# A change to a kernel

A Trainium2 kernel in raw Bass. Each change is traced through the code before it is run; then its result is given, and at the end why.

## The inputs

From the reference program:

~~~python
kernel_name = 'mk_adaln_d2_jaxref_r8_2d658a'
~~~

The reference program's inputs, by name, type and shape:

~~~text
L0_attn_x: float32 [2, 512, 256]
L0_attn_W_rvk: float32 [768, 256]
L0_attn_W_out: float32 [256, 256]
L0_attn_time_decay: float32 [256]
L0_attn_time_first: float32 [256]
L0_ffn_w_router: float32 [256, 32]
L0_ffn_corr_bias: float32 [32]
L0_ffn_gate_w: float32 [32, 256, 176]
L0_ffn_up_w: float32 [32, 256, 176]
L0_ffn_down_w: float32 [32, 176, 256]
L0_ffn_sh_gate_w: float32 [256, 352]
L0_ffn_sh_up_w: float32 [256, 352]
L0_ffn_sh_down_w: float32 [352, 256]
L0_c: float32 [2, 256]
L0_wmod: float32 [256, 1536]
L1_attn_w1: float32 [320, 256]
L1_attn_b1: float32 [320]
L1_attn_conv_w: float32 [320, 320, 4]
L1_attn_conv_b: float32 [320]
L1_attn_wa: float32 [320, 320]
L1_attn_ba: float32 [320]
L1_attn_wx: float32 [320, 320]
L1_attn_bx: float32 [320]
L1_attn_lam: float32 [320]
L1_attn_w2: float32 [256, 320]
L1_attn_b2: float32 [256]
L1_ffn_W1: float32 [1024, 256]
L1_ffn_W2: float32 [256, 1024]
L1_ffn_W3: float32 [1024, 256]
L1_c: float32 [2, 256]
L1_wmod: float32 [256, 1536]
~~~

## The kernel

This version passes the check below. Parts that the changes do not touch are left out, as marked.

~~~python
from contextlib import ExitStack
import numpy as np
import concourse.bass as bass
from concourse import mybir
F32 = mybir.dt.float32
F32R = mybir.dt.float32r
F16 = mybir.dt.float16
BF16 = mybir.dt.bfloat16
I32 = mybir.dt.int32
U32 = mybir.dt.uint32
ALU = mybir.AluOpType
ACT = mybir.ActivationFunctionType
AX = mybir.AxisListType
P = 128
B = 2
S = 512
C = 256
CT = C // P
NT = B * S // P
TB = S // P
# ... lines 21 to 24 left out
TOPK = 6
# ... lines 26 to 36 left out
R = 320
RT = 3
R_ROWS = [P, P, R - 2 * P]
TAPS = 4
PAD = 3
SW = S + 2 * PAD
CONV_K = [(i, 2 * k) for i in range(2) for k in range(TAPS)] + [(2, 0), (2, 4)]
H = 1024
HT = H // P
GATE_ORDER = ((3, 4), (0, 1, 2)), ((0, 1, 2), (3, 4))
GATE_PASSES = (0, 0, (0, 1)), (1, 0, (0, 1)), (0, 1, (0, 1)), (0, 0, (2,)), (1, 0, (2,))
EPS = 1e-5
BIG = 3.0e38
NONE = -1.0e30
START = -1.0e38
(P_TD, P_TF, P_B1, P_CB, P_BA, P_BX, P_LAM, P_C0, P_C1, P_TOK, P_J, P_ZERO) = (
    0, 2, 4, 7, 10, 13, 17, 20, 24, 28, 36, 37)
P_COLS = 40
K_ID, K_TRI, K_HAD, K_IOTA, K_THR = 0, P, 2 * P, 3 * P, 4 * P
K_COLS = 4 * P + G
SA, CA, GA, SB, CB, GB = range(6)
# ... lines 58 to 63 stand in the diff
RVK_COUNT = [{i: 3 * CT * b + RVK_ORDER[b].index((c, i)) + 1 for i in range(3)} for b in range(B) for c in range(CT)]
def two_layers(nc, x_in, small, consts, wmod0, wmod1, w_rvk, w_out, w_router, corr_bias,
               w_gu, w_dn, w_shgu, w_shdn, w_1, w_conv, w_gates, w_2, w_f13, w_f2, out):
    mod_dram = nc.dram_tensor("mod_dram", (B, 6 * C), F32, kind="Internal").ap()
    modg_dram = nc.dram_tensor("modg_dram", (B, C), F32, kind="Internal").ap()
    h2_dram = nc.dram_tensor("h2_dram", (B * S, C), F32, kind="Internal").ap()
    x1_dram = nc.dram_tensor("x1_dram", (P, NT * C), F32, kind="Internal").ap()
    y_dram = nc.dram_tensor("y_dram", ((TOPK + 1) * B * S, C), F32, kind="Internal").ap()
    with ExitStack() as ctx:
        def sb(name, shape, dt=F32):
            return ctx.enter_context(nc.sbuf_tensor(name, shape, dt))
        def sb_at(name, shape):
            at = -(-nc.sbuf_base // 32) * 32
            return sb(name, shape), at
        def rounded(name, at, *shape):
            return nc.alloc_sbuf_tensor_at(name, [P, *shape], F32R, offset=at)[(slice(None),) * (1 + len(shape))]
        def sem(name):
            return ctx.enter_context(nc.semaphore(name))
        bank = [ctx.enter_context(nc.psum_tensor(f"bank{i}", [P, 512], F32)) for i in range(8)]
# ... lines 83 to 191 left out
        YG = 4
# ... lines 193 to 199 left out
        fhw, fhl = [tiles(v[:, 0:HT * S], HT) for v in conv_mem]
        fhh = tiles(conv_mem[1][:, HT * S:2 * HT * S], HT)
# ... lines 202 to 207 left out
        X2 = take1(NT * C).rearrange("p (t c) -> p t c", t=NT)
        w2w, w2l, w2h = parts("w2", RT * C, RT)
        gatew, gatel, gateh = parts("gate", RT * 2 * R, RT)
        f2w, f2l = [tiles(v, HT) for v in take1(HT * C, "f2l")]
        f2t, f2h = [tiles(v, HT) for v in take1(HT * C, "f2h")]
# ... lines 213 to 218 left out
        yg_w = [m[0] if i < 2 else m for i, m in enumerate(yg_mem)]
        yg = [tiles(m, TOPK) for m in yg_w]
        rS, iS, aS, a2 = [tiles(m[:, 0:RT * S], RT) for m in yg_w]
# ... lines 222 to 228 left out
        tmp1 = [tile_mem[:, i * S:(i + 1) * S] for i in (2, 3)]
        w1h = rounded("w1h", tile_mem_at + 4 * 4 * S, CT, R)
        ga1 = tile_mem[:, 4 * S + CT * R:4 * S + CT * R + B * C].rearrange("p (b n) -> p b n", b=B)
        gb1 = gb0
# ... lines 233 to 246 left out
        wm1_in, w1_in, conv_in, gate_in, w2_in, f13_in, f2_in, out_out = [sem(n) for n in (
            "wm1_in", "w1_in", "conv_in", "gate_in", "w2_in", "f13_in", "f2_in", "out_out")]
        act_step, dve_step, pool_step = sem("act_step"), sem("dve_step"), sem("pool_step")
# ... lines 250 to 263 left out
            "gbraw_ready", "garaw_ready", "gacol_ready", "wt_ready", "wgT_done")]
        yT_ready = sem("yT_ready")
        proj_done = sem("proj_done")
        wg_ready, half_done = sem("wg_ready"), sem("half_done")
        x_done = sem("x_done")
        logit_done, score_ready = sem("logit_done"), sem("score_ready")
        mask_ready, rank_done = sem("mask_ready"), sem("rank_done")
        ej_ready, ejT_done, eoff_ready = sem("ej_ready"), sem("ejT_done"), sem("eoff_ready")
        onehot_ready, onehot_used = sem("onehot_ready"), sem("onehot_used")
        onehot_j_ready = sem("onehot_j_ready")
        tile_token_ready = sem("tile_token_ready")
# ... lines 275 to 280 stand in the diff
        comb_done = sem("comb_done")
        w1_done, h1_ready, conv_done = sem("w1_done"), sem("h1_ready"), sem("conv_done")
        gates_done, gates_ready, a_ready, a2_ready, mult_ready, hs_ready = [sem(n) for n in (
            "gates_done", "gates_ready", "a_ready", "a2_ready", "mult_ready", "hs_ready")]
        had_done, had_ready, f2_ready = sem("had_done"), sem("had_ready"), sem("f2_ready")
        mhalf_ready, sp_ready, pads_ready, ix_ready, a2min_ready = [sem(n) for n in (
            "mhalf_ready", "sp_ready", "pads_ready", "ix_ready", "a2min_ready")]
        hT_whole, h1_whole, hc_whole = sem("hT_whole"), sem("h1_whole"), sem("hc_whole")
        (w1_high, w1_low, conv_high, conv_low, gate_high, gate_low, w2_high, w2_low, f13_high, f13_low,
         f2_high, f2_low, hT_low, h1_low, hc_high, hc_low, hs_high, hs_low, fhid_high, fhid_low) = [sem(n) for n in (
             "w1_high", "w1_low", "conv_high", "conv_low", "gate_high", "gate_low", "w2_high", "w2_low",
             "f13_high", "f13_low", "f2_high", "f2_low", "hT_low", "h1_low", "hc_high", "hc_low",
             "hs_high", "hs_low", "fhid_high", "fhid_low")]
        ones_ready = sem("ones_ready")
        fps_done, fsil_ready, fhid_ready = sem("fps_done"), sem("fsil_ready"), sem("fhid_ready")
        def counter(eng, s):
            n = [0]
            def step(ins):
                ins.then_inc(s, 1)
                n[0] += 1
                return n[0]
            def settle(k=None):
                eng.wait_ge(s, n[0] if k is None else k)
# ... lines 304 to 309 left out
        def _(sp_):
# ... lines 311 to 333 left out
            for b in range(B):
                sp_.dma_start(gb0[:, b, :], modg_dram[b:b + 1, :].to_broadcast([P, C])).then_inc(modB_in[0], 16)
# ... lines 336 to 342 left out
            for b in range(B):
                sp_.wait_ge(x_done, b + 1)
# ... lines 345 to 357 left out
            for b in range(B):
                half = slice(b * TB * C, (b + 1) * TB * C)
                sp_.dma_start(X2.rearrange("p t c -> p (t c)")[:, half], x1_dram[:, half]).then_inc(x1_in, 16)
            def pick(t):
                src = y_dram.rearrange("(k t p) c -> t p k c", k=TOPK + 1, p=P)[t, :, 1:TOPK + 1, :]
                sp_.dma_start(yg[t % YG], src).then_inc(yg_in[t % YG], 16)
# ... lines 364 to 367 left out
            for k in range(0, HT, 4):
                sp_.dma_start(f2w[:, k:k + 4, :], w_f2[:, k:k + 4, :]).then_inc(f2_in, 16)
# ... lines 370 to 374 left out
            for b in range(B):
                src = mod_dram[b:b + 1, GA * C:(GA + 1) * C].to_broadcast([P, C])
                sp_.dma_start(ga1[:, b, :], src).then_inc(modB_in[1], 16)
            for i in range(RT):
                sp_.dma_start(gatew[:, i, :], w_gates[:, i, :]).then_inc(gate_in, 16)
            sp_.wait_ge(comb_done, NT)
            for b in range(B):
                src = mod_dram[b:b + 1, GB * C:(GB + 1) * C].to_broadcast([P, C])
                sp_.dma_start(gb1[:, b, :], src).then_inc(modB_in[1], 16)
            for k in range(CT):
# ... lines 385 to 394 stand in the diff
                for _ in range(n):
                    pe.matmul(dst, ident, ident, start=True, stop=True)
            def mod_columns(chunks):
                for n in chunks:
                    for j in range(CT * n, CT * (n + 1)):
                        for k in range(CT):
                            mm = pe.matmul(bank[COL_BANK][:, B * j:B * (j + 1)], wm0[:, k, j * P:(j + 1) * P],
                                           silc[:, B * k:B * (k + 1)], start=(k == 0), stop=(k == CT - 1))
                mm.then_inc(modT_done, 1)
            def gate_row(n):
# ... lines 405 to 423 left out
            def mod_cols(chunks, row, rows, at=5):
                pe.wait_ge(modrow_ready, rows)
                for n in chunks:
                    for h in range(CT):
                        j = CT * n + h
                        mm = pe.transpose(bank[at][:, B * j:B * (j + 1)], row[:, j * P:(j + 1) * P], ident[0:B, 0:B])
                mm.then_inc(modT_done, 1)
            def transposes(n, b, wait_free, banks=(0, 1)):
# ... lines 432 to 434 left out
                for c in range(CT):
                    for t in range(TB):
                        mm = pe.transpose(bank[banks[c]][:, t * P:(t + 1) * P], norm[:, b * TB + t, c * P:(c + 1) * P], ident)
# ... lines 438 to 444 left out
            def preload_x(b, banks):
                for t in range(TB):
                    pe.matmul(bank[banks[t // 2]][:, (t % 2) * C:(t % 2 + 1) * C], ident, X[:, b * TB + t, :],
                              start=(t % 2 == 0), stop=False, skip_group_check=True)
            def project(b, banks):
                for t in range(TB):
                    for k in range(CT):
                        mm = pe.matmul(bank[banks[t // 2]][:, (t % 2) * C:(t % 2 + 1) * C],
# ... lines 453 to 456 left out
                mm.then_inc(proj_done, 1)
# ... lines 458 to 499 left out
            for b in range(B):
                transposes(B + b, b, (x_done, b) if b else None, LN2_BANKS[b])
# ... lines 502 to 517 left out
            def shared_out(b, banks, ts):
                for t in ts:
                    for k in range(SHT):
                        mm = pe.matmul(bank[banks[t // 2]][:, (t % 2) * C:(t % 2 + 1) * C],
                                       sh_hid[0:SH_ROWS[k], k, t * P:(t + 1) * P], shdn[0:SH_ROWS[k], k, :],
                                       start=(k == 0), stop=(k == SHT - 1))
                if ts[-1] == TB - 1:
                    mm.then_inc(shy_done, 1)
            pe.wait_ge(sh_in, 32)
            pe.wait_ge(x_done, B)
# ... lines 528 to 629 left out
            for h in range(HT):
                mm = pe.matmul(bank[(6, 7, 2, 3)[h // 2]][:, (h % 2) * C:(h % 2 + 1) * C],
                               con[:, K_HAD:K_HAD + P], f2w[:, h, :], start=True, stop=True)
                if h % 2:
                    mm.then_inc(had_done, 1)
            def products(*groups):
                for i, (wi, xi) in enumerate(((0, 0), (1, 0), (0, 1))):
                    for dst, w, x, w_first, waits, done in groups:
                        for k, pair in enumerate(zip(w[wi], x[xi])):
                            for at, signal, count in waits.get(i, ()):
                                if at == k:
                                    pe.wait_ge(signal, count)
                            lhs, rhs = pair if w_first else pair[::-1]
                            mm = pe.matmul(dst, lhs, rhs, start=(i == 0 and k == 0), stop=(i == 2 and k == len(w[0]) - 1),
                                           skip_group_check=len(groups) > 1)
                        if i == 2 and done is not None:
                            mm.then_inc(done, 1)
            def both(h, l, get):
                return get(h), get(l)
            def hidden1(b):
# ... lines 650 to 653 left out
                waits = {0: [(k, hT_ready, CT * (4 + b) + k + 1) for k in range(CT)], 1: [(0, w1_low, 1)],
                         2: [(k, hT_low, CT * b + k + 1) for k in range(CT)]}
                products(*[(bank[2 + m][0:R_ROWS[m], :],
                            both(w1h, w1l, lambda v: [v[:, k, m * P:m * P + R_ROWS[m]] for k in range(CT)]),
                            both(xh, xl, lambda v: [v[:, k, :] for k in range(CT)]),
                            True, waits if m == 0 else {}, w1_done) for m in range(RT)])
            def conv(b, ms):
                pe.wait_ge(conv_high, 1)
                for m in ms:
                    if b and m == 1:
                        pe.wait_ge(gates_ready, 2 * RT)
                    waits = {0: [(k, h1_ready, RT * b + i + 1) for k, (i, o) in enumerate(CONV_K) if o == 0],
                             1: [(0, conv_low, 1)],
                             2: [(k, h1_low, RT * b + i + 1) for k, (i, o) in enumerate(CONV_K) if o == 0]}
                    products((bank[(7, 5, 6)[m]][0:R_ROWS[m], :],
                              both(convh, convl, lambda v: [v[:, k, m * P:m * P + R_ROWS[m]] for k in range(len(CONV_K))]),
                              both(h1h, h1l, lambda v: [v[i][:, o:o + S] for i, o in CONV_K]),
                              True, waits if m == ms[0] else {}, conv_done))
            def gates(b):
                pe.wait_ge(gate_high, 1)
                waits = {(0, 0): [(hc_high, RT * b + 1)], (0, 1): [(hc_high, RT * b + 2)],
# ... lines 675 to 677 left out
                for i, ms in enumerate(GATE_ORDER[b]):
                    if b == 0 and i:
                        pe.wait_ge(h1_whole, 2 * RT)
                    if b and i:
                        pe.wait_ge(hc_whole, RT * 2)
                    for p, (w, x, ks) in enumerate(GATE_PASSES):
                        for m in ms:
                            for k in ks:
                                if i == 0 and m == ms[0]:
                                    for signal, count in waits[p, k]:
                                        pe.wait_ge(signal, count)
                                mm = pe.matmul(bank[2 + m][:, :], (gateh, gatel)[w][:, k, m * P:(m + 1) * P],
                                               (hch, hcl)[x][:, k, :], start=(p == 0 and k == 0), stop=(p == 4),
# ... lines 691 to 710 stand in the diff
                    n = HT * b + pair[-1]
                    if n >= 3:
                        pe.wait_ge(fhid_ready, n - 2)
                    waits = {0: [(0, f13_high, CT)] + [(k, hT_ready, CT * (6 + b) + k + 1) for k in range(CT)],
                             1: [(0, f13_low, CT)], 2: [(k, hT_low, CT * (2 + b) + k + 1) for k in range(CT)]}
# ... lines 716 to 747 stand in the diff
            act.wait_ge(par_in, 32)
            act.activation(silc[:, :], par[:, P_C0:P_C0 + 8], ACT.Silu).then_inc(silc_ready, 1)
            step(act.activation(wneg[:, :], par[:, P_TD:P_TD + CT], ACT.Exp))
            settle()
            step(act.activation(wneg[:, :], wneg[:, :], ACT.Copy, scale=-1.0))
            def modulated(n, b, layer, sh, sc, banks=(0, 1)):
                if n in (0, 2, 4):
                    act.wait_ge(modcol_ready, n // 2 + 1)
                if layer == 1:
                    for dst, done in (([xh[:, c, :] for c in range(CT)], hT_ready),
                                      ([xw[:, c, :] for c in range(CT)], hT_whole)):
                        for c in range(CT):
                            if done is hT_ready:
                                act.wait_ge(normT_done, CT * n + c + 1)
                            act.activation(dst[c], bank[banks[c]][:, :], ACT.Identity,
# ... lines 763 to 765 left out
                for c in range(CT):
                    act.wait_ge(normT_done, CT * n + c + 1)
                    dst = hT[:, c, b * S:(b + 1) * S]
                    act.activation(dst, bank[banks[c]][:, :], ACT.Identity, bias=modcol[:, layer, CT * sh + c, b:b + 1],
# ... lines 770 to 794 left out
            def late_columns():
                act.wait_ge(modT_done, 2)
                src = bank[COL_BANK]
                w = CT * B
                act.activation(gb_raw, src[0:B, 256:256 + C], ACT.Copy).then_inc(gbraw_ready, 1)
                act.activation(gacol[:, 0, :], src[:, w * GA:w * (GA + 1)], ACT.Copy).then_inc(garaw_ready, 1)
                dst = modcol[:, 0, :, :].rearrange("p j b -> p (j b)")
                act.activation(dst[:, w * SB:w * (SB + 1)], src[:, w * SB:w * (SB + 1)], ACT.Copy)
                act.activation(dst[:, w * CB:w * (CB + 1)], src[:, w * CB:w * (CB + 1)], ACT.Identity, bias=1.0)\
# ... lines 804 to 839 left out
            for sh, sc in ((SA, CA), (SB, CB)):
                w = CT * B
                dst = modcol[:, 1, :, :].rearrange("p j b -> p (j b)")
                act.activation(dst[:, w * sh:w * (sh + 1)], bank[4][:, w * sh:w * (sh + 1)], ACT.Copy)
                ins = act.activation(dst[:, w * sc:w * (sc + 1)], bank[4][:, w * sc:w * (sc + 1)], ACT.Identity, bias=1.0)
            ins.then_inc(modcol_ready, 1)
            def keep_x(b):
# ... lines 847 to 850 left out
                ins.then_inc(x_done, 1)
# ... lines 852 to 878 left out
            def shared_copy(b, banks):
# ... lines 880 to 882 left out
                for h in range(2):
                    dst = shared_y[:, b * TB + 2 * h:b * TB + 2 * h + 2, :].rearrange("p t c -> p (t c)")
                    ins = act.activation(dst, bank[banks[h]][:, :], ACT.Copy)
# ... lines 886 to 927 left out
            for i, k in enumerate((6, 7, 2, 3)):
                act.wait_ge(had_done, i + 1)
                act.activation(f2t[:, 2 * i:2 * i + 2, :].rearrange("p h c -> p (h c)"), bank[k][:, :], ACT.Copy)\
                   .then_inc(had_ready, 1)
            def recur_hidden(b):
                if b:
                    act.wait_ge(conv_done, RT)
                for dst, done in ((h1h, h1_ready), (h1w, h1_whole)):
                    for m in range(RT):
# ... lines 937 to 939 left out
                        places = [dst[m][0:n, PAD:PAD + S]]
                        if m == 2:
                            places.append(dst[m][64:128, PAD - 2:PAD - 2 + S])
# ... lines 943 to 955 left out
            def gate_sigmoids(b):
                if b:
                    act.wait_ge(proj_done, 3)
# ... lines 959 to 961 left out
                outs = ((rS[:, 0, :], 0, P_BA, 0), (rS[:, 1, :], 1, P_BA + 1, 0),
                        (iS[:, 0, :], 2, P_BX, 0), (iS[:, 1, :], 3, P_BX + 1, 0),
                        (rS[0:64, 2, :], 4, P_BA + 2, 0), (iS[0:64, 2, :], 4, P_BX + 2, 64))
                for dst, m, k, p0 in sorted(outs, key=lambda v: order.index(v[1])):
                    act.wait_ge(gates_done, 5 * b + order.index(m) + 1)
                    n = dst.shape[0]
                    act.activation(dst, bank[2 + m][p0:p0 + n, :], ACT.Sigmoid, bias=par[p0:p0 + n, k:k + 1])\
                       .then_inc(gates_ready, 1)
            def decays(b):
                act.wait_ge(gates_ready, 2 * RT * (b + 1))
                act.wait_ge(sp_ready, 1)
                for dst, row, done in ((a2, 5, a2_ready), (aS, 4, a_ready)):
                    for m in range(RT):
                        n = R_ROWS[m]
                        act.activation(dst[0:n, m, :], rS[0:n, m, :], ACT.Exp, scale=sp[0:n, row, m:m + 1]).then_inc(done, 1)
            def roots(b):
                act.wait_ge(a2min_ready, 2 * (b + 1))
                for v in (a2[:, 0:2, :], a2[0:64, 2, :]):
                    act.activation(v, v, ACT.Sqrt, bias=1.0, scale=-1.0).then_inc(mult_ready, 1)
            def recur_high(b):
                for m in range(RT):
                    n = R_ROWS[m]
                    act.wait_ge(hs_ready, RT * b + m + 1)
                    act.activation(hsh[0:n, m, :], iS[0:n, m, :], ACT.Copy).then_inc(hs_high, 1)
            def ffn_high(b, h):
                n = HT * b + h
                act.wait_ge(fhid_ready, n + 1)
                act.activation(fhh[:, h, :], fhw[:, h, :], ACT.Copy).then_inc(fhid_high, 1)
            def ffn_silu(b, extra=None):
                for h in range(HT):
                    n = HT * b + h
                    act.wait_ge(fps_done, 2 * n + 1)
                    if n >= 2:
                        act.wait_ge(fhid_ready, n - 1)
                    act.activation(fsil[n % 2], bank[2 + 2 * (n % 3)][:, :], ACT.Silu).then_inc(fsil_ready, 1)
                    if b and h == 1:
                        act.wait_ge(proj_done, 5)
                    if h:
                        ffn_high(b, h - 1)
                    if extra:
                        extra(h)
                ffn_high(b, HT - 1)
# ... lines 1004 to 1008 left out
            conv_out(0)
            modulated(5, 1, 1, SA, CA)
            recur_hidden(1)
            for k in range(CT):
                weight_high(f13h[:, k, :], f13w[:, k, :], (f13_in, 16 * 2 * CT), f13_high)
            gate_sigmoids(0)
            decays(0)
            roots(0)
            recur_high(0)
            conv_out(1)
# ... lines 1019 to 1025 stand in the diff
        def _(pool):
            step, settle = counter(pool, pool_step)
            def inverse_root(n):
                ts = slice((n % B) * TB, (n % B + 1) * TB)
                pool.wait_ge(ve_ready, n + 1)
                if n == 0:
                    pool.wait_ge(mhalf_ready, 1)
                pool.tensor_tensor(rstd[:, ts], ve[:, ts], mhalf[:, ts], ALU.pow).then_inc(rstd_ready, 1)
            for n in range(B):
                inverse_root(n)
            for n in range(B, 2 * B):
# ... lines 1037 to 1071 left out
            for v in h1l + h1h:
                for cols in (slice(0, PAD), slice(PAD - 2 + S, SW)):
                    ins = pool.tensor_copy(v[:, cols], zero.to_broadcast([P, cols.stop - cols.start]))
# ... lines 1075 to 1079 left out
        def _(dve):
# ... lines 1081 to 1096 left out
            step(ts_(didx[:, :], didx[:, :], par[:, P_J:P_J + 1], None, ALU.add))
            def mod_cols(layer, pairs, n):
                dve.wait_ge(modT_done, n + 1)
                for sh, sc in pairs:
                    w = CT * B
                    dst = modcol[:, layer, :, :].rearrange("p j b -> p (j b)")
                    dve.tensor_copy(dst[:, w * sh:w * (sh + 1)], bank[5][:, w * sh:w * (sh + 1)])
                    ins = ts_(dst[:, w * sc:w * (sc + 1)], bank[5][:, w * sc:w * (sc + 1)], 1.0, None, ALU.add)
                ins.then_inc(modcol_ready, 1)
            def gate_floor(g, sign, size, done=None):
                step(stt(size, g, -1.0, g, ALU.mult, ALU.max))
                settle()
                ts_(sign, g, 0.0, 2.0, ALU.is_ge, ALU.mult)
                step(ts_(size, size, 0.25, None, ALU.max))
                settle()
                if done is None:
                    return step(stt(g, sign, -1.0, size, ALU.add, ALU.mult))
                stt(size, sign, -1.0, size, ALU.add, ALU.mult).then_inc(done, 1)
            def norm_stats(t, src):
                step(dve.bn_stats(out=stats[:, t, :], in_=src(t)))
# ... lines 1117 to 1121 left out
            def x2(t):
                return X2[:, t, :]
            def sum_stats(b):
                for t in range(TB):
                    if t % 2 == 0:
                        dve.wait_ge((half_done, proj_done)[t // 2], b + 1)
                    norm_stats(b * TB + t, x_sum)
            def variance(n, src, stats_done=False):
                b = n % B
                tiles = range(b * TB, (b + 1) * TB)
                if not stats_done:
                    for t in tiles:
                        norm_stats(t, src)
# ... lines 1135 to 1138 left out
                ts_(ve[:, b * TB:(b + 1) * TB], mv[:, b * TB:(b + 1) * TB, 1], EPS, None, ALU.add).then_inc(ve_ready, 1)
            def normalise(n, src):
# ... lines 1141 to 1143 left out
                for t in range((n % B) * TB, (n % B + 1) * TB):
                    ins = ts_(norm[:, t, :], src(t), mv[:, t, 0:1], rstd[:, t:t + 1], ALU.subtract, ALU.mult)
                ins.then_inc(norm_ready, 1)
            def layer_norm(n, src, stats_done=False):
                variance(n, src, stats_done)
                normalise(n, src)
            def residual(x, b, gate, done, free, tmp, banks=(0, 1)):
                dve.wait_ge(proj_done, done)
                g = gate.unsqueeze(1).to_broadcast([P, 2, C])
                for h in range(2):
                    step(tt(tmp[h].rearrange("p (t c) -> p t c", t=2),
                            bank[banks[h]][:, :].rearrange("p (t c) -> p t c", t=2), g, ALU.mult))
                settle()
                for h in range(2):
                    v = x[:, b * TB + 2 * h:b * TB + 2 * h + 2, :]
                    ins = tt(v, v, tmp[h].rearrange("p (t c) -> p t c", t=2), ALU.add)
                ins.then_inc(x_done, 1)
                dve.wait_ge(x_done, free)
            def exponents(u):
# ... lines 1163 to 1169 left out
                step(dve.tensor_tensor_scan(O[:, 1:S + 1], wneg[:, c:c + 1].to_broadcast([P, S]), k, START,
                                            ALU.add, ALU.max))
# ... lines 1172 to 1174 left out
                stt(mz[u % 2], k, par[:, P_TF + c:P_TF + c + 1], O[:, 0:S], ALU.add, ALU.subtract)\
                    .then_inc(exparg_ready, 1)
            def sums(u):
# ... lines 1178 to 1181 left out
                weighted = step(tt(Bv, a2_, v, ALU.mult))
                step(dve.tensor_tensor_scan(Q[:, 1:S + 1], a1, a2_, 0.0, ALU.mult, ALU.add))
                settle(weighted)
                step(dve.tensor_tensor_scan(PP[:, 1:S + 1], a1, Bv, 0.0, ALU.mult, ALU.add))
                dve.wait_ge(exp_ready, 4 * u + 4)
                settle()
                step(tt(a2_, r, PP[:, 0:S], ALU.mult))
                step(tt(r, r, Q[:, 0:S], ALU.mult))
                settle()
                tt(r, r, m, ALU.add).then_inc(den_ready, 1)
                tt(m, m, v, ALU.mult).then_inc(v_used, 1)
                dve.wait_ge(v_used, u + 1)
                step(tt(a2_, a2_, m, ALU.add))
            def outputs(u):
# ... lines 1196 to 1198 left out
                step(tt(r, r, inv, ALU.mult))
                settle()
                step(stt(inv, r, -2.0, inv, ALU.add, ALU.mult))
                dve.wait_ge(sig_ready, u + 1)
                step(tt(num, num, sig[u % 2], ALU.mult))
                settle()
                dve.wait_ge(rvk_done, 3 * CT * (b + 1))
                stt(hT[:, c, b * S:(b + 1) * S], num, -1.0, inv, ALU.mult, ALU.mult).then_inc(yT_ready, 1)
# ... lines 1207 to 1230 left out
            def choose(b):
                dve.wait_ge(score_ready, b + 1)
                ts = slice(b * TB, (b + 1) * TB)
                step(tt(sfc[:, ts, :], scores[:, ts, :], cbias[:, :].unsqueeze(1).to_broadcast([P, TB, E]), ALU.add))
                settle()
                f4 = sfc[:, ts, :].rearrange("p t (g a b) -> p (t g a) b", g=G, a=2)
                fl = lambda v: v[:, ts].rearrange("p t g a -> p (t g a)")
# ... lines 1238 to 1240 left out
                tt(m1[:, ts], hi2[:, ts, :, 0], hi2[:, ts, :, 1], ALU.max)
                tt(m2[:, ts], hi2[:, ts, :, 0], hi2[:, ts, :, 1], ALU.min)
                step(tt(m3[:, ts], lo2[:, ts, :, 0], lo2[:, ts, :, 1], ALU.max))
                settle()
                step(tt(m2[:, ts], m2[:, ts], m3[:, ts], ALU.max))
                settle()
                step(tt(gsx[:, ts, 0:G], m1[:, ts], m2[:, ts], ALU.add))
# ... lines 1248 to 1255 left out
                step(ts_(gmask[:, ts], grep[:, ts, 0:G], -0.5 * BIG, None, ALU.is_lt))
                settle()
                step(ts_(gpen[:, ts], gmask[:, ts], -1.0, -NONE, ALU.add, ALU.mult))
                f3 = sfc[:, ts, :].rearrange("p t (g a) -> p t g a", g=G)
                bc = lambda v: v[:, ts].unsqueeze(3).to_broadcast([P, TB, G, EG])
                x3 = sfx[:, ts, 0:E].rearrange("p t (g a) -> p t g a", g=G)
                step(tt(x3, f3, bc(gmask), ALU.mult))
                settle()
                step(tt(x3, x3, bc(gpen), ALU.add))
# ... lines 1265 to 1271 left out
                step(ts_(mask[:, ts, :], srep[:, ts, 0:E], -0.5 * BIG, None, ALU.is_lt))
                settle()
                dve.tensor_copy(mask16[:, ts, :], mask[:, ts, :]).then_inc(mask_ready, 1)
# ... lines 1275 to 1280 left out
            def shared_hidden(b, ms):
                for m in ms:
# ... lines 1283 to 1286 left out
                    tt(sh_hid[0:k, m, :], sh_sil[0:k, :], bank[3 + 2 * m][0:k, :], ALU.mult).then_inc(shhid_ready, 1)
# ... lines 1288 to 1290 left out
            step(tt(cmp8[:, :, :], bank[1][:, 0:E].unsqueeze(2).to_broadcast([P, E, G]),
                    con[:, K_THR:K_THR + G].unsqueeze(1).to_broadcast([P, E, G]), ALU.is_gt))
            settle()
            step(dve.tensor_reduce(ntile[:, :], cmp8[:, :, :], AX.X, ALU.add))
            settle()
            step(dve.tensor_tensor_scan(incl[:, :], onesE[:, :], ntile[:, :], 0.0, ALU.mult, ALU.add))
            settle()
            step(ts_(last_quad[:, :], incl[0:1, E - 1:E], -1.0, None, ALU.add))
# ... lines 1299 to 1302 left out
            step(ts_(base[:, :], base[:, :], float(P), 1.0, ALU.mult, ALU.add))
            dve.tensor_reduce(ej[:, :], ejcmp[:, :], AX.X, ALU.add).then_inc(ej_ready, 1)
            settle()
            shared_hidden(0, range(1, 2))
            step(tt(pos[:, :, :], bank[0][:, 0:NT * E].rearrange("p (t e) -> p t e", t=NT),
                    base[:, :].unsqueeze(1).to_broadcast([P, NT, E]), ALU.add))
            settle()
            step(tt(pos[:, :, :], pos[:, :, :], mask[:, :, :], ALU.mult))
# ... lines 1311 to 1314 left out
            step(ts_(pidx[:, :, :], ptop[:, :, :], -1.0, 0.0, ALU.add, ALU.max))
# ... lines 1316 to 1321 left out
            def onehots_j(t):
# ... lines 1323 to 1325 left out
                tt(onehot_j[:, t % TB * TOPK:(t % TB + 1) * TOPK, :],
                   iota16[:, 0:SLOT_TILES + 1].unsqueeze(1).to_broadcast(shape),
                   pflt[:, 0, t, 0:TOPK].unsqueeze(2).to_broadcast(shape), ALU.is_equal).then_inc(onehot_j_ready, 1)
# ... lines 1329 to 1333 left out
            for t in range(NT):
                if t + 2 < NT:
                    onehots_j(t + 2)
                for k in range(TOPK):
                    if n >= OS:
                        dve.wait_ge(onehot_used, n - OS + 1)
                    ts_(onehot_s[:, n % OS, :], iota16[:, :], pflt[:, 1, t, k:k + 1], float(2 ** k), ALU.is_equal, ALU.mult)\
# ... lines 1341 to 1353 left out
            def tile_hidden(q, r):
                dve.wait_ge(sil_ready, 4 * q + (r + 1))
                tt(hid[r % 2], sil[r % 2], bank[2 + r % 2][:, M:2 * M], ALU.mult).then_inc(hid_ready, 1)
# ... lines 1357 to 1391 left out
            def choice_weights(ks):
                eq, eqs = srep[:, :, 0:E], sfx[:, :, 0:E]
                for k in ks:
                    step(tt(eq, pos[:, :, :], ptop[:, :, k:k + 1].to_broadcast([P, NT, E]), ALU.is_equal))
                    settle()
                    step(tt(eqs, eq, scores[:, :, :], ALU.mult))
                    settle()
                    step(dve.tensor_reduce(wk[:, :, k], eqs, AX.X, ALU.add))
# ... lines 1400 to 1404 left out
            def decay_rates():
                dve.wait_ge(act_step, 6)
                step(tt(sp[:, 3, :], sp[:, 3, :], sp[:, 1, :], ALU.add))
                settle()
                ts_(sp[:, 4, :], sp[:, 3, :], -8.0, None, ALU.mult)
                ts_(sp[:, 5, :], sp[:, 3, :], -16.0, None, ALU.mult).then_inc(sp_ready, 1)
            def combine(*ts):
                dve.wait_ge(shy_ready, ts[-1] // TB + 1)
                for k in range(TOPK):
                    for t in ts:
# ... lines 1415 to 1417 left out
                        last = step(stt(acc, yg[t % YG][:, k, :], wk[:, t, k:k + 1], acc, ALU.mult, ALU.add))
                        settle(last - len(ts) + 1)
                for t in ts:
                    last = step(tt(shared_y[:, t, :], shared_y[:, t, :], gb0[:, t // TB, :], ALU.mult))
                    settle(last - len(ts) + 1)
                for t in ts:
                    settle(last - len(ts) + 1 + ts.index(t))
                    tt(X2[:, t, :], X2[:, t, :], shared_y[:, t, :], ALU.add).then_inc(comb_done, 1)
                dve.wait_ge(comb_done, ts[-1] + 1)
            def gated_input(b):
                dve.wait_ge(a2_ready, RT * (b + 1))
                for v in (a2[:, 0:2, :], a2[0:64, 2, :]):
                    ts_(v, v, 1.0, None, ALU.min).then_inc(a2min_ready, 1)
                dve.wait_ge(gates_ready, 2 * RT * (b + 1))
                for rows, ms in ((P, slice(0, 2)), (64, slice(2, 3))):
# ... lines 1433 to 1462 stand in the diff
                settle()
            def input_low(n):
                for c in range(CT):
                    dve.wait_ge(hT_whole, CT * (n - 4) + c + 1)
                    low_part(xl[:, c, :], xw[:, c, :], xh[:, c, :]).then_inc(hT_low, 1)
            def modulated1(n, b, sh, sc):
                for dst, done in ((xh, hT_ready), (xw, hT_whole)):
                    for c in range(CT):
                        dve.wait_ge(normT_done, CT * n + c + 1)
                        ts_(dst[:, c, :], bank[c][:, :], modcol[:, 1, CT * sc + c, b:b + 1],
                            modcol[:, 1, CT * sh + c, b:b + 1], ALU.mult, ALU.add).then_inc(done, 1)
            def hidden_low(b):
                for m in range(RT):
                    dve.wait_ge(h1_whole, RT * b + m + 1)
                    places = [(slice(0, R_ROWS[m]), slice(PAD, PAD + S))]
                    if m == 2:
                        places.append((slice(64, P), slice(PAD - 2, PAD - 2 + S)))
# ... lines 1480 to 1487 stand in the diff
                    low_part(dst, hc[0:n, m, :], hch[0:n, m, :]).then_inc(hc_low, 1)
            def recur_low(b):
                for m in range(RT):
                    n = R_ROWS[m]
                    dve.wait_ge(hs_high, RT * b + m + 1)
                    low_part(hsl[0:n, m, :], iS[0:n, m, :], hsh[0:n, m, :]).then_inc(hs_low, 1)
            def ffn_low(b, h):
                dve.wait_ge(fhid_high, HT * b + h + 1)
                low_part(fhl[:, h, :], fhw[:, h, :], fhh[:, h, :]).then_inc(fhid_low, 1)
            def ffn_hidden(b, extra=None):
                for h in range(HT):
                    n = HT * b + h
                    dve.wait_ge(fsil_ready, n + 1)
                    dve.wait_ge(fps_done, 2 * n + 2)
                    if b and h == 0:
                        dve.wait_ge(proj_done, 5)
                    tt(fhw[:, h, :], fsil[n % 2], bank[3 + 2 * (n % 3)][:, :], ALU.mult).then_inc(fhid_ready, 1)
# ... lines 1505 to 1508 left out
                ffn_low(b, HT - 1)
# ... lines 1510 to 1529 left out
            layer_norm(5, x2, stats_done=True)
            dve.tensor_copy(hsl[64:65, 2, :], par[64:65, P_ZERO:P_ZERO + 1].to_broadcast([1, S]))
            dve.tensor_copy(hsh[64:65, 2, :], onesE[64:65, 0:1].to_broadcast([1, S])).then_inc(ones_ready, 1)
            weight_low(gatel, gatew, gateh, (gate_high, 1), gate_low)
            conv_low_part(0)
            input_low(5)
            hidden_low(1)
            weight_low(w2l, w2w, w2h, (w2_high, 1), w2_low)
            gate_floor1(ga1, 16 * B)
            for k in range(CT):
                weight_low(f13l[:, k, :], f13w[:, k, :], f13h[:, k, :], (f13_high, k + 1), f13_low)
# ... lines 1541 to 1568 stand in the diff
    return q + (r + d) // 4, (r + d) % 4
def _cols(a, rows=P):
    n = -(-a.shape[0] // rows) * rows
    padded = np.zeros((n,) + a.shape[1:], a.dtype)
    padded[:a.shape[0]] = a
    return np.ascontiguousarray(np.moveaxis(padded.reshape((n // rows, rows) + a.shape[1:]), 0, 1))
def _flat(a):
    return np.ascontiguousarray(a.reshape(a.shape[0], -1))
def _hadamard(n):
    h = np.ones((1, 1), np.float32)
    while h.shape[0] < n:
        h = np.block([[h, h], [h, -h]])
    return h
def _lay_out(i):
# ... lines 1583 to 1606 left out
    conv = np.concatenate([taps[:, :2].reshape(P, 2 * TAPS, R),
# ... lines 1608 to 1612 left out
    return {
# ... lines 1614 to 1623 left out
        "w_conv": conv,
# ... lines 1625 to 1638 left out
~~~

## The check

Each version is built for the chip and then run in the instruction-level simulator with its race detector on. The run must end, and the outputs must be finite and agree with the reference within bounds. A version can fail by a data race, a semaphore race, a deadlock, NaN or inf, wrong values, a read of memory that it has not written, or a refusal by the build. The simulator fills memory that was never written with NaN and refuses most reads of bytes that still belong to an earlier tile.

## Change 1, to the kernel above

~~~diff
--- before.py
+++ after.py
@@ -58,6 +58,10 @@
 MOD_BANKS = 0, 1, 4
 COL_BANK = 5
 RES_BANKS = (0, 1), (2, 3)
+PAIR_BANKS = (0, 0, 1, 1)
+LAST_BANKS = (0, 0, 1, 4)
+LAST_PIECES = range(2), range(2, 3), range(3, 4)
+OUT_BANKS = (6, 7)
 LN2_BANKS = (5, 7), (0, 1)
 ROW_BANKS = (5, 7), (0, 1)
 RVK_ORDER = [[(c, i) for i in order for c in range(CT)] for order in ((0, 1, 2), (0, 2, 1))]
@@ -275,6 +279,7 @@
         gidx_ready, didx_ready = sem("gidx_ready"), sem("didx_ready")
         shps_done, shsil_ready, shhid_ready = sem("shps_done"), sem("shsil_ready"), sem("shhid_ready")
         shy_done, shy_ready = sem("shy_done"), sem("shy_ready")
+        last_done, last_ready = sem("last_done"), sem("last_ready")
         tx_done, xgT_ready, gu_done, sil_ready, hid_ready, th_done, hidT_ready, dn_done, y_ready = [
             sem(n) for n in ("tx_done", "xgT_ready", "gu_done", "sil_ready", "hid_ready", "th_done",
                              "hidT_ready", "dn_done", "y_ready")]
@@ -385,10 +390,13 @@
                 for h in range(2):
                     sp_.dma_start(f13w[:, k, h * H:(h + 1) * H], w_f13[:, k, h * H:(h + 1) * H]).then_inc(f13_in, 16)
             ov = out.rearrange("(t p) c -> p t c", p=P)
-            for b in range(B):
-                sp_.wait_ge(x_done, 2 * B + b + 1)
-                sp_.dma_start(ov[:, b * TB:(b + 1) * TB, :], X2[:, b * TB:(b + 1) * TB, :]).then_inc(out_out, 16)
-            sp_.wait_ge(out_out, 16 * B)
+            sp_.wait_ge(x_done, 2 * B + 1)
+            sp_.dma_start(ov[:, 0:TB, :], X2[:, 0:TB, :]).then_inc(out_out, 16)
+            for i, ts in enumerate(LAST_PIECES):
+                sp_.wait_ge(last_ready, i + 1)
+                part = slice(TB + ts[0], TB + ts[-1] + 1)
+                sp_.dma_start(ov[:, part, :], X2[:, part, :]).then_inc(out_out, 16)
+            sp_.wait_ge(out_out, 16 * (1 + len(LAST_PIECES)))
         @block.tensor
         def _(pe):
             def keep_busy(n, dst):
@@ -691,20 +699,20 @@
                                                skip_group_check=True)
                             if p == 4:
                                 mm.then_inc(gates_done, 1)
-            def project3(data, w, free, waits, ts=range(TB)):
+            def project3(data, w, free, waits, ts=range(TB), banks=PAIR_BANKS, pieces=None):
                 if free:
                     pe.wait_ge(*free)
                 for t in ts:
-                    products((bank[t // 2][:, (t % 2) * C:(t % 2 + 1) * C], w, data(t), False,
-                              waits if t == ts[0] else {}, proj_done if t == TB - 1 else None))
-            def recur_out(b, free):
+                    products((bank[banks[t]][:, (t % 2) * C:(t % 2 + 1) * C], w, data(t), False,
+                              waits if t == ts[0] else {}, pieces or (proj_done if t == TB - 1 else None)))
+            def recur_out(b, free, banks=PAIR_BANKS):
                 pe.wait_ge(ones_ready, 1)
                 pe.wait_ge(w2_high, 1)
                 rows = (P, P, R_ROWS[2] + 1)
                 project3(lambda t: both(hsh, hsl, lambda v: [v[0:rows[k], k, t * P:(t + 1) * P] for k in range(RT)]),
                          both(w2h, w2l, lambda v: [v[0:rows[k], k, :] for k in range(RT)]), free,
                          {0: [(k, hs_high, RT * b + k + 1) for k in range(RT)], 1: [(0, w2_low, 1)],
-                          2: [(k, hs_low, RT * b + k + 1) for k in range(RT)]})
+                          2: [(k, hs_low, RT * b + k + 1) for k in range(RT)]}, banks=banks)
             def ffn_in(b, hs_):
                 x = both(xh, xl, lambda v: [v[:, k, :] for k in range(CT)])
                 for pair in [(h,) for h in hs_] if hs_[0] else [(0, 1)] + [(h,) for h in hs_[2:]]:
@@ -716,32 +724,31 @@
                     products(*[(bank[2 + 2 * ((HT * b + h) % 3) + up][:, :],
                                 both(f13h, f13l, lambda v: [v[:, k, up * H + h * P:up * H + (h + 1) * P] for k in range(CT)]),
                                 x, True, waits if h == 0 and up == 0 else {}, fps_done) for h in pair for up in range(2)])
-            def ffn_out(b, free, ts):
+            def ffn_out(b, free, ts, pieces=None):
                 waits = {0: [(0, f2_high, 1)] + [(k, fhid_high, HT * b + k + 1) for k in range(HT)],
                          1: [(0, f2_low, 1)], 2: [(k, fhid_low, HT * b + k + 1) for k in range(HT)]}
                 project3(lambda t: both(fhh, fhl, lambda v: [v[:, k, t * P:(t + 1) * P] for k in range(HT)]),
-                         both(f2h, f2l, lambda v: [v[:, k, :] for k in range(HT)]), free, waits if ts[0] == 0 else {}, ts)
+                         both(f2h, f2l, lambda v: [v[:, k, :] for k in range(HT)]), free, waits if ts[0] == 0 else {}, ts, LAST_BANKS if pieces else PAIR_BANKS, pieces)
             transposes(4, 0, (shy_ready, 2))
             hidden1(0)
             conv(0, range(RT))
             transposes(5, 1, (hT_whole, CT))
             hidden1(1)
             gates(0)
-            conv(1, range(2))
+            conv(1, range(RT))
             recur_out(0, (hT_whole, CT * 2))
-            conv(1, range(2, RT))
             gates(1)
             transposes(6, 0, (x_done, 3))
             pe.wait_ge(gates_ready, 2 * RT * B)
-            ffn_in(0, range(6))
-            recur_out(1, (hT_whole, CT * 3))
-            ffn_in(0, range(6, HT))
-            ffn_out(0, (x_done, 4), range(2))
+            ffn_in(0, range(HT))
+            recur_out(1, (fhid_ready, 6), [OUT_BANKS[t // 2] for t in range(TB)])
+            ffn_out(0, (hT_whole, CT * 3), range(2))
             transposes(7, 1, (fhid_ready, HT), (4, 5))
             ffn_out(0, None, range(2, TB))
             pe.wait_ge(hT_whole, CT * 4)
+            pe.wait_ge(x_done, 4)
             ffn_in(1, range(HT))
-            ffn_out(1, (x_done, 5), range(TB))
+            ffn_out(1, (x_done, 5), range(TB), last_done)
         @block.scalar
         def _(act):
             step, settle = counter(act, act_step)
@@ -1019,7 +1026,7 @@
             weight_high(f2h, f2w, (f2_ready, 1), f2_high)
             gate_sigmoids(1)
             decays(1)
-            ffn_silu(0, lambda h: h == 1 and roots(1) or h == 3 and recur_high(1))
+            ffn_silu(0, lambda h: h == 2 and roots(1) or h == 4 and recur_high(1))
             modulated(7, 1, 1, SB, CB, (4, 5))
             ffn_silu(1)
         @block.gpsimd
@@ -1433,30 +1440,33 @@
                     ins = tt(iS[0:rows, ms, :], iS[0:rows, ms, :], hc[0:rows, ms, :], ALU.mult)
                 ins.then_inc(ix_ready, 1)
             def recurrence(b):
+                recurrence_inputs(b)
+                recurrence_scans(b)
+            def recurrence_inputs(b):
                 dve.wait_ge(ix_ready, b + 1)
                 dve.wait_ge(mult_ready, 2 * (b + 1))
                 for rows, ms in ((P, slice(0, 2)), (64, slice(2, 3))):
-                    last = step(tt(iS[0:rows, ms, :], iS[0:rows, ms, :], a2[0:rows, ms, :], ALU.mult))
+                    step(tt(iS[0:rows, ms, :], iS[0:rows, ms, :], a2[0:rows, ms, :], ALU.mult))
+            def recurrence_scans(b):
                 settle()
                 dve.wait_ge(a_ready, RT * (b + 1))
                 for m in range(RT):
                     n = R_ROWS[m]
                     dve.tensor_tensor_scan(iS[0:n, m, :], aS[0:n, m, :], iS[0:n, m, :], 0.0, ALU.mult, ALU.add)\
                        .then_inc(hs_ready, 1)
-            def hadamard_adds():
+            def hadamard_adds(*ws):
                 dve.wait_ge(had_ready, 4)
-                src, dst = f2t, f2w
-                for w in (1, 2, 4):
+                for w in ws:
+                    src, dst = (f2w, f2t) if w == 2 else (f2t, f2w)
+                    settle()
                     s5 = src.rearrange("p (i a j) c -> p i a (j c)", a=2, j=w)
                     d5 = dst.rearrange("p (i a j) c -> p i a (j c)", a=2, j=w)
                     ins = [tt(d5[:, :, 0, :], s5[:, :, 0, :], s5[:, :, 1, :], ALU.add),
                            tt(d5[:, :, 1, :], s5[:, :, 0, :], s5[:, :, 1, :], ALU.subtract)]
                     if w < 4:
                         step(ins[1])
-                        settle()
                     else:
                         ins[1].then_inc(f2_ready, 1)
-                    src, dst = dst, src
             def gate_floor1(v, loaded):
                 dve.wait_ge(modB_in[1], loaded)
                 gate_floor(v.rearrange("p b n -> p (b n)"), *tmp1)
@@ -1480,8 +1490,8 @@
                     for rows, cols in places:
                         ins = low_part(h1l[m][rows, cols], h1w[m][rows, cols], h1h[m][rows, cols])
                     ins.then_inc(h1_low, 1)
-            def conv_low_part(b):
-                for m in range(RT):
+            def conv_low_part(b, ms=range(RT)):
+                for m in ms:
                     n = R_ROWS[m]
                     dve.wait_ge(hc_whole, RT * b + m + 1)
                     dst = hcl[:, m, :] if m < 2 else hch[64:P, m, :]
@@ -1541,28 +1551,41 @@
             gated_input(0)
             recurrence(0)
             recur_low(0)
-            hadamard_adds()
+            hadamard_adds(1)
+            conv_low_part(1, range(2))
+            hadamard_adds(2)
+            conv_low_part(1, range(2, RT))
+            hadamard_adds(4)
             residual(X2, 0, ga1[:, 0, :], 3, 3, tmp1)
             layer_norm(6, x2)
-            conv_low_part(1)
             weight_low(f2l, f2w, f2h, (f2_high, 1), f2_low)
             modulated1(6, 0, SB, CB)
             input_low(6)
             gated_input(1)
             def other_sequence(h):
-                if h == 1:
-                    recurrence(1)
+                if h == 2:
+                    recurrence_inputs(1)
                 if h == 3:
+                    recurrence_scans(1)
+                if h == 4:
                     recur_low(1)
-                if h == 5:
-                    residual(X2, 1, ga1[:, 1, :], 4, 4, tmp1)
             ffn_hidden(0, other_sequence)
+            residual(X2, 1, ga1[:, 1, :], 4, 4, tmp1, OUT_BANKS)
             layer_norm(7, x2)
             gate_floor1(gb1, 32 * B)
             residual(X2, 0, gb1[:, 0, :], 5, 5, tmp1)
             input_low(7)
             ffn_hidden(1)
-            residual(X2, 1, gb1[:, 1, :], 6, 6, tmp1)
+            for ts in LAST_PIECES:
+                n, w = len(ts), len(ts) * C
+                at = (ts[0] % 2) * C
+                g = gb1[:, 1, :].unsqueeze(1).to_broadcast([P, n, C])
+                v = tmp1[ts[0] // 2][:, at:at + w].rearrange("p (t c) -> p t c", t=n)
+                x = X2[:, TB + ts[0]:TB + ts[-1] + 1, :]
+                dve.wait_ge(last_done, ts[-1] + 1)
+                step(tt(v, bank[LAST_BANKS[ts[0]]][:, at:at + w].rearrange("p (t c) -> p t c", t=n), g, ALU.mult))
+                settle()
+                tt(x, x, v, ALU.add).then_inc(last_ready, 1)
 def early(q, r, n):
     return isinstance(q, int) and 4 * q + r < n
 def near(q, r, d):
~~~

### Trace

1. Hunks in order.
 - Constants: PAIR_BANKS, LAST_BANKS (0,0,1,4), LAST_PIECES, OUT_BANKS (6,7).
 - Semaphores last_done and last_ready.
 - SP tail: one store for the first half of X2, three for the second.
 - PE: `project3` takes banks and pieces; `conv(1)` runs whole before `recur_out(0)`; `ffn_in(0)` runs whole before `recur_out(1)`, which moves to banks 6/7; an x_done wait comes before `ffn_in(1)`; `ffn_out(1)` signals last_done.
 - ACT: roots(1) moves to h=2 and recur_high(1) to h=4.
 - DVE: recurrence and hadamard_adds are split, conv_low_part(1) moves earlier, residual(X2,1) comes after ffn_hidden(0), and the last residual goes in pieces.

2. Does conv(1) m=2 lose its waits? Waits now apply only at m=0. That dict covers CONV_K entries with o == 0, which are i=0, 1 and 2, so h1_ready and h1_low reach 6 before m=2. Bank 6 was gates(0) m=4. `pe.wait_ge(gates_ready, 2 * RT)` at m=1 requires 6, which is all six sigmoid reads. Bank 6 is free.

3. Are gates(1) banks free? Banks 2, 3, 4 held gates(0), covered by the same gates_ready 6. Banks 5 and 6 are written only after `pe.wait_ge(hc_whole, RT * 2)`, by which time conv_out(1) has signalled its three tiles. The body of conv_out is left out.

4. conv_low_part(1) now precedes residual(X2,0) and its proj_done 3. It writes hcl and hch[64:P,2]. Is gates(0) still reading them? DVE passed gates_ready 6 in gated_input(0), so gates(0) has ended. conv_out(1) on ACT follows recur_high(0), whose hs_ready waits put it after gated_input(0)'s reads of hc. Whether hcl shares bytes with hsl, which recur_out(0) may still be reading, depends on allocation lines left out; no printed line shows such sharing.

5. Does that move make a cycle? DVE waits hc_whole 4..6 from ACT's conv_out(1). ACT needs conv_done 4..6 from PE. PE needs h1_low (hidden_low(1), earlier on DVE) and gates_ready 6 (earlier on ACT). On ACT `weight_high(f2h, f2w, (f2_ready, 1), ...)` comes after conv_out(1), so its wait on hadamard_adds(4) closes no loop. recur_out(0) needs only hs_low and w2_low, both signalled before hadamard_adds(1).

6. Hadamard ping-pong. w=1: f2t to f2w. w=2: f2w to f2t. w=4: f2t to f2w. These match the old swaps. `settle()` now opens each pass; for w=2 it waits the step of w=1's second instruction, and for w=4 that of w=2. The new conv_low instructions in between use hc_low and do not disturb the counter. f2_ready is still raised once.

7. ffn_in(0, range(8)). Pair (0,1) goes to banks 2-5, h=2 to 6/7, h=3 to 2/3 after fhid_ready 1, h=5 to 6/7 after 3, h=6 to 2/3 after 4, h=7 to 4/5 after 5. Before it, gates_ready 12 frees banks 2-6, and hc_whole 6 in gates(1) frees 7.

8. recur_out(1) on banks [6,6,7,7]: the last users are h=5's silu (6) and product (7). `(fhid_ready, 6)` means h=5's product is done, and that product waited fsil_ready 6. The later h=6 and h=7 sit in banks 2-5, so no collision.

9. Does the new interleave hang? Where DVE calls `extra` inside the loop is left out. At h=2 recurrence_inputs waits mult_ready 4. ACT runs roots(1) after silu 2 and ffn_high(0,1), which need fhid_ready 2, given by h=0 and h=1. roots needs a2min_ready 4 from gated_input(1), earlier on DVE. At h=3 the scans settle on the two iS steps and wait a_ready 6 (decays(1)). At h=4 recur_low waits hs_high 4..6; ACT gives these after silu 4 and ffn_high(0,3), needing fhid_ready 4 and hs_ready 4..6, all present. PE's h=4 needs only fhid_ready 2. The lambda's `or` works: roots returns None, then `h == 4` is false.

10. hsh and hsl overwrites for sequence 1: ACT waited proj_done 3 in gate_sigmoids(1), DVE waited it in residual(X2,0), so recur_out(0) has read them.

11. residual(X2,1,...,OUT_BANKS) waits proj_done 4. Intermediate increments: recur_out(1) gives 4; ffn_out(0, range(2)) gives none, since t never reaches TB-1; range(2,4) gives 5. PE then needs norm_ready for transposes(7), which DVE reaches through layer_norm(7). No ring: recur_out(1) precedes it on PE.

12. ffn_out(0) on bank 0 waits hT_whole 6. Counts are 2 per n for n=4,5,6, so 6 means transposes(6)'s banks 0 and 1 were read. The second call with free None uses bank 1, covered by the same wait. transposes(7) on 4/5 waits fhid_ready 8, releasing h=7.

13. ffn_in(1): n=8 has n%3=2, banks 6/7. These were just read by residual(X2,1); the added `pe.wait_ge(x_done, 4)` closes that. n=9 (banks 2/3) waits fhid_ready 7. n=10 (4/5) waits 8, and hT_whole 8 covers modulated(7).

14. Last projection: t=0,1 in bank 0, t=2 in bank 1 columns 0:256, t=3 in bank 4 columns 256:512. x_done 5 frees 0 and 1. Bank 4's last user is n=13; t=0 waits fhid_high up to 16, which follows every product. Each t has its own start, and t=1's start clears only bits of t=0's finished group. In the Trainium skill's PSUM page the data stays when bits are cleared, so t=0's result survives.

15. Final DVE pieces. Piece 0: last_done 2, bank 0, at=0, w=512, tmp1[0]. Piece 1: last_done 3, bank 1, at=0, w=256. Piece 2: last_done 4, bank 4, at=256, tmp1[1][:,256:512]. PE writes bank 1 or 4 while bank 0 is read, and bank 4 while bank 1 is read. The scratch slices are disjoint, `settle()` orders product before add, and each product has one PSUM input. X2 indices are 4:6, 6, 7.

16. SP: x_done 5 is residual(X2,0) with gb1; last_ready 1, 2, 3 release slices 4:6, 6:7, 7:8. The out_out final wait is 64 for four stores, the only wait on it. No printed line needs x_done 6 or proj_done 6.

17. xh for sequence 1: ACT's modulated(7) follows ffn_silu(0), which waited fps_done 15; the product of h=7 waits 16. modulated(7) waits normT_done 15, 16 from transposes(7), later on PE than all of ffn_in(0). Closed by PE's order with completion in program order, as the Trainium skill's tensor engine page states.

18. Weighing: no fault is found in the printed lines. The riskiest new access is recur_out(1) into banks 6/7 and ffn_in(1)'s reuse of them, closed by `(fhid_ready, 6)` and `pe.wait_ge(x_done, 4)`. The residual doubt is buffer sharing in unprinted lines around conv_low_part(1). The forecast is a pass.

Verdict before the run: it passes the check (chance of passing: 85 in 100).

### Result

The version passed the check. It also gave the right result on a Trainium2 chip.

## Why change 1 passed

A near version failed with a data race:

~~~text
PsumBankConflict: PSUM bank conflict (core 0): DVE READ(bank1) and the earlier PE WRITE(bank1) both use PSUM bank 1, partitions 0-31, and nothing orders them: the earlier instruction is PE instruction #1520 and engine DVE is only synchronized with PE instructions through #1501.
Prior Instruction I-2162 :  PE Matmult out=[dt.float32@bank1_set+256:[[512, 128], [1, 256]]] in=[dt.float32r@f2h_57_set+512:[[2048, 128], [1, 256]], dt.float32r@conv_r_51_set+1408:[[8990, 128], [1, 128]]] start_tensor_calc=False stop_tensor_calc=False tile_size=(128, 128) tile_position=(0, 0) 
[cut]
~~~

From that version to this one (the hunks that bear on the fault; one other is left out):

~~~diff
--- before.py
+++ after.py
@@ -59,4 +59,6 @@
 COL_BANK = 5
 RES_BANKS = (0, 1), (2, 3)
+PAIR_BANKS = (0, 0, 1, 1)
+LAST_BANKS = (0, 0, 1, 4)
 LAST_PIECES = range(2), range(2, 3), range(3, 4)
 OUT_BANKS = (6, 7)
@@ -698,11 +700,11 @@
                             if p == 4:
                                 mm.then_inc(gates_done, 1)
-            def project3(data, w, free, waits, ts=range(TB), banks=(0, 1), pieces=None):
+            def project3(data, w, free, waits, ts=range(TB), banks=PAIR_BANKS, pieces=None):
                 if free:
                     pe.wait_ge(*free)
                 for t in ts:
-                    products((bank[banks[t // 2]][:, (t % 2) * C:(t % 2 + 1) * C], w, data(t), False,
+                    products((bank[banks[t]][:, (t % 2) * C:(t % 2 + 1) * C], w, data(t), False,
                               waits if t == ts[0] else {}, pieces or (proj_done if t == TB - 1 else None)))
-            def recur_out(b, free, banks=(0, 1)):
+            def recur_out(b, free, banks=PAIR_BANKS):
                 pe.wait_ge(ones_ready, 1)
                 pe.wait_ge(w2_high, 1)
@@ -727,5 +729,5 @@
                          1: [(0, f2_low, 1)], 2: [(k, fhid_low, HT * b + k + 1) for k in range(HT)]}
                 project3(lambda t: both(fhh, fhl, lambda v: [v[:, k, t * P:(t + 1) * P] for k in range(HT)]),
-                         both(f2h, f2l, lambda v: [v[:, k, :] for k in range(HT)]), free, waits if ts[0] == 0 else {}, ts, pieces=pieces)
+                         both(f2h, f2l, lambda v: [v[:, k, :] for k in range(HT)]), free, waits if ts[0] == 0 else {}, ts, LAST_BANKS if pieces else PAIR_BANKS, pieces)
             transposes(4, 0, (shy_ready, 2))
             hidden1(0)
@@ -1582,5 +1584,5 @@
                 x = X2[:, TB + ts[0]:TB + ts[-1] + 1, :]
                 dve.wait_ge(last_done, ts[-1] + 1)
-                step(tt(v, bank[ts[0] // 2][:, at:at + w].rearrange("p (t c) -> p t c", t=n), g, ALU.mult))
+                step(tt(v, bank[LAST_BANKS[ts[0]]][:, at:at + w].rearrange("p (t c) -> p t c", t=n), g, ALU.mult))
                 settle()
                 tt(x, x, v, ALU.add).then_inc(last_ready, 1)
~~~

The riskiest place is the last projection, where DVE now drains banks while PE is still computing later pieces. `LAST_PIECES` makes t=2 and t=3 separate pieces: DVE waits `last_done` 3, then reads t=2, while PE may already be writing t=3.

`LAST_BANKS = (0, 0, 1, 4)` keeps them apart. t=2 is read from bank 1, columns 0:256, and t=3 is written to bank 4, columns 256:512. t=0 and t=1 share bank 0, but one piece covers both and waits `last_done` 2.

The near version indexed `banks[t // 2]` with (0, 1), so t=2 and t=3 shared bank 1. Its message shows PE #1520 writing `bank1_set+256`, the t=3 half, from `f2h`, against a DVE read of bank 1 with PE known only through #1501. The reading piece is likely t=2, since `last_done` 3 does not cover t=3. Disjoint columns do not help: the Trainium skill's PSUM page sets the rule per bank and quadrant.

Bank 4 is free by then. Its last user is n=13, and t=0 waits `fhid_high` up to 16, after every product. Banks 6 and 7 are guarded by `(fhid_ready, 6)` on entry to `recur_out(1)` and by `pe.wait_ge(x_done, 4)` before `ffn_in(1)`.

The trace in hindsight. The forecast was right. Steps 14 and 15 decided it: they place t=3 in bank 4 and note that PE writes banks 1 or 4 while bank 0 is read, and bank 4 while bank 1 is read. Step 18 names banks 6 and 7 as the riskiest access, though the near run failed at the last pieces.

Step 5 is false in "recur_out(0) needs only hs_low and w2_low": it also waits `ones_ready` 1, `w2_high` 1, `hT_whole` 4 and `hs_high` up to 3. The lack of a cycle stands.

Steps 3, 4 and 9 rested partly on left-out lines: conv_out's body, buffer allocation, and the place of the `extra` call. The pass shows no simulator fault from them, and the chip run gave right results.

To carry over. When a PSUM drain is split so that reading overlaps later matmuls, check that no piece being read shares a bank and quadrant with a piece still being written, even at disjoint columns, and that any bank newly borrowed has had its last reader waited for.
